# Grouped-query attention with quantized weights, plus a routed low-rank linear branch

A Trainium2 kernel in raw Bass, and a series of changes to it. Each change is traced through the code, then its result is given.

For each of two batches the kernel normalises 1024 tokens, adds a base linear layer and a routed low-rank branch into `Y`, then runs eight units of rotary grouped-query attention whose output projections are also added into `Y`. The tensor engine walks the list `STEPS` in order; its results go to the banks of `ring`, to `turned_ps` and to `O_ps`, and operands are split into a high and a low part for three-product matmuls. The scalar, vector, gpsimd and sync engines walk the same list, and `behind` decides in which entry of the loop each step is served, from a modelled clock and a delay. Semaphore counts, most of them numbered by position in `STEPS`, order the engines: `take_ring` and `take_turned` guard PSUM reuse, `pt_low` releases split tiles, and `Seen` leaves out a wait whose count has already been awaited.

## The inputs

The reference program's inputs, by name, type and shape:

~~~text
L0_attn_hidden_states: float32 [2, 1024, 512]
L0_attn_scales_q: float32 [4, 4096]
L0_attn_scales_k: float32 [4, 1024]
L0_attn_scales_v: float32 [4, 1024]
L0_attn_scales_o: float32 [32, 512]
L0_attn_qw_q: int32 [512, 4096]
L0_attn_qw_k: int32 [512, 1024]
L0_attn_qw_v: int32 [512, 1024]
L0_attn_qw_o: int32 [4096, 512]
L0_ffn_W_base: float32 [512, 512]
L0_ffn_b_base: float32 [512]
L0_ffn_W_router: float32 [8, 512]
L0_ffn_A_stack: float32 [8, 16, 512]
L0_ffn_B_stack: float32 [8, 512, 16]
~~~

## The kernel

This version passes the check below. Parts that the changes do not touch are left out, as marked.

~~~python
import concourse.bass as bass
from concourse import mybir
from contextlib import ExitStack
import numpy as np
P = 128
BATCH, TOKENS, HID = 2, 1024, 512
NT = TOKENS // P
KT = HID // P
HALF = 512
NKV, REP = 8, 4
NEXP, RANK = 8, 16
ER = NEXP * RANK
AR = ER + NEXP
ZERO = 8.0
EPS = 1e-5
SCALING = 2.0
MASKED = -3.0e38
UNITS = BATCH * NKV
RING, TURNS = 4, 3
WEIGHT_SPAN = 125.0
WEIGHTS = ["k", "q0", "v", "q1", "q2", "q3", "o0", "o1", "o2", "o3"]
INPUTS = ["k", "q0", "v", "q1", "q2", "q3"]
PREPARED = ["o0", "o1", "q0", "k", "v", "o2", "o3", "q1", "q2", "q3"]
EARLY = "F S T T S T V T S V S V F V F F F F F F F"
LATE = "T T T S V T S V T F V T S V T V T S V T V F V V F F F F F F"
LAST = "T F T T V F V T V T V S T V S T V S T V S V V V F F F F F F"
def fillers(u, last):
    q = lambda h, c: ("project", u, f"q{h}", c)
    out = lambda p, c: [("output", u, p, 4 * c + t) for t in range(4)]
    parts = [[q(1, 0)], [q(1, 1)], [q(2, 0)], [q(2, 1)], [q(3, 0)] + out(0, 0), [q(3, 1)] + out(0, 1), [],
             out(1, 0)]
    if last:
        return parts, out(1, 1)
    n = u + 1
    parts[6] = [("project", n, "q0", 0)]
    parts[7] = [("project", n, "k", 0), ("project", n, "k", 1), ("project", n, "q0", 1)] + parts[7]
    return parts, [("project", n, "v", 0), ("project", n, "v", 1)] + out(1, 1)
def unit(u, last):
    parts, tail = fillers(u, last)
    steps = [("turn_v", u, 0), ("turn_v", u, 1)]
    for h in range(REP):
        for c, pattern in ((0, EARLY), (1, LATE if h + 1 < REP else LAST)):
            n = 4 * (c + 1)
            if c == 0:
                scores = [("scores", u, h, i) for i in range(4, 8)]
            elif h + 1 < REP:
                scores = [("scores", u, h + 1, i) for i in range(4)]
            else:
                scores = [] if last else [("scores", u + 1, 0, i) for i in range(4)]
            of = {"T": [("turn", u, h, c, j) for j in range(n)], "V": [("values", u, h, c, j) for j in range(n)],
                  "S": scores, "F": list(parts[2 * h + c])}
            for letter in pattern.split():
                if of[letter]:
                    steps.append(of[letter].pop(0))
            assert not any(of.values()), (h, c, of)
    return steps + tail
def tensor_order():
    steps = []
    for b in range(BATCH):
        u = b * NKV
        steps += [("turn_x", b, 0)]
        for t in range(NT):
            if t + 1 < NT:
                steps.append(("turn_x", b, t + 1))
            steps.append(("linear", b, t))
        steps += [("project", u, "k", 0), ("project", u, "k", 1), ("project", u, "q0", 0), ("project", u, "q0", 1)]
        steps += [("turn_hidden", b, 0), ("turn_hidden", b, 1)]
        steps += [("lowrank", b, 0), ("lowrank", b, 1), ("project", u, "v", 0), ("project", u, "v", 1),
                  ("lowrank", b, 2), ("lowrank", b, 3)]
        steps += [("scores", u, 0, i) for i in range(4)]
        for g in range(NKV):
            steps += unit(u + g, g == NKV - 1)
    return steps
def weight_order():
    order = {-1: [(0, w) for w in INPUTS]}
    for u in range(UNITS):
        order[u] = [(u, w) if w[0] == "o" else (u + 1, w) for w in PREPARED if w[0] == "o" or u + 1 < UNITS]
    return order
def length(step):
    kind = step[0]
    if kind == "scores":
        return 0.18 * (step[3] + 1)
    return {"project": 2.8, "values": 0.7, "output": 1.4, "linear": 4.5, "lowrank": 1.4}.get(kind, 0.44)
def begins(steps):
    at, t, rotated, acted = [], 0.0, {}, {}
    for s in steps:
        if s[0] == "scores":
            t = max(t, rotated[s[1], f"q{s[2]}", s[3] // 4], *(rotated[s[1], "k", c] for c in range(s[3] // 4 + 1)))
        elif s[0] == "turn":
            t = max([t] + [acted[s[1], s[2], 4 * s[3] + q] for q in range(4)])
        at.append(t)
        t += length(s)
        if s[0] == "project":
            rotated[s[1:]] = t + 6.0
        elif s[0] == "scores":
            acted[s[1:]] = t + 2.6
    return at + [t]
def behind(steps, us, *kinds):
    at = begins(steps)
    due, n = [[] for _ in at], 0
    for k, s in enumerate(steps):
        if s[0] in kinds:
            while n < len(steps) and at[n] < at[k] + length(s) + us:
                n += 1
            due[n].append(s)
    return due
def weights_due(steps, us):
    at = begins(steps)
    began = [at[steps.index(("turn_v", u, 0))] for u in range(UNITS)]
    due = [[] for _ in at]
    for u in range(UNITS):
        weights = weight_order()[u]
        for k, w in enumerate(weights):
            t = began[u] + WEIGHT_SPAN * k / len(weights) + us
            due[sum(x < t for x in at[:-1])].append(w)
    return due
def ring_places(steps):
    size = {"project": 1, "output": 1, "linear": 2, "lowrank": 2}
    held, places, at = [None] * RING, {}, 0
    for s in steps:
        if s[0] == "scores":
            n = 1 if s[3] < 4 else 2
        elif s[0] in size:
            n = size[s[0]]
        else:
            continue
        if at + n > RING:
            at = 0
        places[s] = (at, n, [x for x in dict.fromkeys(held[at:at + n]) if x])
        held[at:at + n] = [s] * n
        at = (at + n) % RING
    return places
class Seen:
    def __init__(self):
        self.known = {}
    def new(self, sem, value):
        if value <= self.known.get(sem.num, 0):
            return False
        self.known[sem.num] = value
        return True
def build_program(nc, x, scales_q, scales_k, scales_v, scales_o, qw_q, qw_k, qw_v, qw_o,
                  w_base_t, b_base, ar_t, b_t, rope_cos, rope_sin, eye, mask, expert_ids, out):
    f32, f32r, bf16 = mybir.dt.float32, mybir.dt.float32r, mybir.dt.bfloat16
    i32, u32 = mybir.dt.int32, mybir.dt.uint32
    ALU, ACT, AX = mybir.AluOpType, mybir.ActivationFunctionType, mybir.AxisListType
    STEPS = tensor_order()
    PLACES = ring_places(STEPS)
    def numbers(*kinds):
        return {s: n + 1 for n, s in enumerate(s for s in STEPS if s[0] in kinds)}
    TURNED = ("turn", "turn_v", "turn_x", "turn_hidden")
    ring_number = numbers("project", "scores", "output", "linear", "lowrank")
    turn_number = numbers(*TURNED)
    score_number = {s[1:]: n for s, n in numbers("scores").items()}
    read_number = numbers("output", "linear", "lowrank")
    rope_number = {s[1:]: n + 1 for n, s in enumerate(s for s in STEPS if s[0] == "project" and s[2] != "v")}
    value_number = {s[1:]: n + 1 for n, s in enumerate(s for s in STEPS if s[0] == "project" and s[2] == "v")}
    head_number = {s[1:4]: n + 1 for n, s in enumerate(s for s in STEPS if s[0] == "values" and s[4] == 4 * s[3] + 3)}
    weight_number = {uw: n for n, uw in enumerate(uw for of in weight_order().values() for uw in of)}
    columns = {"k": (qw_k, scales_k, 1, 0), "v": (qw_v, scales_v, 1, 0)}
    columns |= {f"q{h}": (qw_q, scales_q, REP, h) for h in range(REP)}
    ctx = ExitStack()
    with ctx:
        def sb(name, shape, dt=f32):
            return ctx.enter_context(nc.sbuf_tensor(name, shape, dt))
        def sem(name):
            return ctx.enter_context(nc.semaphore(name))
        xnT_high = sb("xnT_high", [P, KT, TOKENS], f32r)
        xnT_low = sb("xnT_low", [P, KT, TOKENS], f32r)
        Y = sb("Y", [P, NT, HID])
        W_high = sb("W_high", [P, len(WEIGHTS), HID], f32r)
        W_low = sb("W_low", [P, len(WEIGHTS), HID], f32r)
        K_high = sb("K_high", [P, TOKENS], f32r)
        K_low = sb("K_low", [P, TOKENS], f32r)
# ... lines 174 to 178 left out
        probs = sb("probs", [P, prob_at[NT]])
        PT_high = sb("PT_high", [P, TURNS, HALF], f32r)
        PT_low = sb("PT_low", [P, TURNS, HALF], f32r)
        ctx_high = sb("ctx_high", [P, REP, TOKENS], f32r)
        ctx_low = sb("ctx_low", [P, REP, TOKENS], f32r)
        cos_sb = sb("cos_sb", [P, TOKENS])
        sin_sb = sb("sin_sb", [P, TOKENS])
# ... lines 186 to 206 left out
        best_at = sb("best_at", [P, NT, 8], u32)
        best_id = sb("best_id", [P, NT, 8])
        column = sb("column", [P, 2, NT])
        router = sb("router", [P, NT, NEXP])
        lin_high = ctx_high[:, :, :].rearrange("p a b -> p (a b)")
        lin_low = ctx_low[:, :, :].rearrange("p a b -> p (a b)")
        LIN = {"base": (0, KT * HID), "ar": (KT * HID, KT * AR), "b": (KT * HID + KT * AR, HID)}
        lin_bias = KT * HID + KT * AR + HID
        lin_raw = probs[:, 2 * HID:2 * HID + lin_bias]
        bias_raw = R_sb[0:1, :]
        xn = probs[:, 0:2 * HID].rearrange("p (n h) -> p n h", n=2)
        hidden = probs[:, 3 * NT * P:4 * NT * P]
        hT_high = PT_high[:, 0:2, :].rearrange("p a b -> p (a b)").rearrange("p (t n) -> p t n", t=NT)
        hT_low = PT_low[:, 0:2, :].rearrange("p a b -> p (a b)").rearrange("p (t n) -> p t n", t=NT)
        VT = probs[:, prob_at[4]:prob_at[4] + TOKENS]
        ring = ctx.enter_context(nc.psum_tensor("ring", [P, RING, HALF], f32))
        turned_ps = [ctx.enter_context(nc.psum_tensor(f"turned{n}", [P, HALF], f32)) for n in range(TURNS)]
        O_ps = ctx.enter_context(nc.psum_tensor("O_ps", [P, HALF], f32))
        row_sums = nc.dram_tensor("row_sums", (4, 1, HALF), f32, kind="Internal").ap()
        ring_full = sem("ring_full")
        turned = sem("turned")
        o_full = sem("o_full")
        negmax_ready = sem("negmax_ready")
        pt_low = sem("pt_low")
        ring_read = sem("ring_read")
        rinv_ready = sem("rinv_ready")
# ... lines 233 to 261 left out
        def weight_source(u, w):
            g = u % NKV
            if w[0] == "o":
                h = g * REP + int(w[1])
                return qw_o[h * P:(h + 1) * P, :], scales_o[h:h + 1, :].to_broadcast([P, HID])
            q, s, rep, h = columns[w]
# ... lines 268 to 270 left out
        def half(c):
            return slice(c * HALF, (c + 1) * HALF)
        def place(step):
            at, n, _ = PLACES[step]
            return ring[:, at, :] if n == 1 else ring[:, at:at + n, :]
        def score_place(u, h, i):
            at = PLACES["scores", u, h, i][0]
            return ring[:, :, :].rearrange("p a b -> p (a b)")[:, at * HALF:at * HALF + (i + 1) * P]
        def turned_place(step):
            return turned_ps[(turn_number[step] - 1) % TURNS]
# ... lines 281 to 296 left out
        out_tiles = out.rearrange("b (t p) h -> b p t h", p=P)
        last_add = {(b, c): read_number["output", b * NKV + NKV - 1, 1, 4 * c + 3]
                    for b in range(BATCH) for c in range(2)}
        block = ctx.enter_context(nc.Block())
        @block.sync
        def _(sp):
            seen = Seen()
            def load_weight(u, w):
                n = weight_number[u, w]
                if n >= 2:
                    if seen.new(w_done, n - 1):
                        sp.wait_ge(w_done, n - 1)
                src, scales = weight_source(u, w)
                dst, sdst = raw[:, n % 2, :], scl[:, n % 2, :]
                if w[0] != "o":
                    dst = dst.rearrange("p (k n) -> p k n", k=KT)
                    sdst = sdst.rearrange("p (k n) -> p k n", k=KT)
                sp.dma_start(dst, src).then_inc(w_loaded[n % 2], 16)
                sp.dma_start(sdst, scales).then_inc(w_loaded[n % 2], 16)
            def spread(u, h, c):
                n = head_number[u, h, c]
                slot = row_sums[n % 4]
                if seen.new(rinv_ready, n):
                    sp.wait_ge(rinv_ready, n)
                if n > 4:
                    if seen.new(r_loaded, 16 * (n - 4)):
                        sp.wait_ge(r_loaded, 16 * (n - 4))
                sp.dma_start(slot.rearrange("a (t p) -> p (a t)", p=P),
                             rinv[:, 4 * c:4 * c + 4], allow_slow_non_contiguous=True).then_inc(r_stored, 16)
                if seen.new(r_stored, 16 * n):
                    sp.wait_ge(r_stored, 16 * n)
                if n > 1:
                    if seen.new(ctx_made, n - 1):
                        sp.wait_ge(ctx_made, n - 1)
                sp.dma_start(R_sb[:, :], slot.to_broadcast([P, HALF])).then_inc(r_loaded, 16)
            def load_x(b, c):
                if b:
                    if seen.new(stored, 16 * (2 * (b - 1) + c + 1)):
                        sp.wait_ge(stored, 16 * (2 * (b - 1) + c + 1))
                tiles = slice(4 * c, 4 * c + 4)
                sp.dma_start(Y[:, tiles, :], x_tiles[b][:, tiles, :]).then_inc(x_loaded, 16)
            def store_y(b, c):
                if seen.new(ring_read, last_add[b, c]):
                    sp.wait_ge(ring_read, last_add[b, c])
                tiles = slice(4 * c, 4 * c + 4)
                sp.dma_start(out_tiles[b][:, tiles, :], Y[:, tiles, :]).then_inc(stored, 16)
            load_x(0, 0)
            sp.dma_start(ident[:, :], eye).then_inc(const_loaded, 16)
            load_x(0, 1)
            for dst, src in ((ctx_f[:, 0:P], mask), (ids[:, :], expert_ids), (cos_sb[:, :], rope_cos),
                             (sin_sb[:, :], rope_sin)):
                sp.dma_start(dst, src).then_inc(const_loaded, 16)
            weights, sums = weights_due(STEPS, -8.0), behind(STEPS, 1.0, "turn")
            outputs = behind(STEPS, 0.8, "output")
            for u, w in weight_order()[-1]:
                load_weight(u, w)
            for n in range(len(STEPS) + 1):
                for _, u, h, c, j in sums[n]:
                    if j == 0:
                        spread(u, h, c)
                for u, w in weights[n]:
                    load_weight(u, w)
                for _, u, p, t in outputs[n]:
                    if u % NKV == NKV - 1 and p == 1 and t % 4 == 3:
                        store_y(u // NKV, t // 4)
                        if u + 1 < UNITS:
                            load_x((u + 1) // NKV, t // 4)
            if seen.new(stored, 16 * 2 * BATCH):
                sp.wait_ge(stored, 16 * 2 * BATCH)
        @block.gpsimd
        def _(pool):
            seen = Seen()
            own_count = [0]
            def own(instruction):
                instruction.then_inc(pool_own, 1)
                own_count[0] += 1
                if seen.new(pool_own, own_count[0]):
                    pool.wait_ge(pool_own, own_count[0])
            def scale_weight(u, w):
                n = weight_number[u, w]
                if seen.new(w_loaded[n % 2], 32 * (n // 2 + 1)):
                    pool.wait_ge(w_loaded[n % 2], 32 * (n // 2 + 1))
                as_float = raw[:, n % 2, :].bitcast(f32)
                own(nc.gpsimd.tensor_scalar(as_float, raw[:, n % 2, :], -ZERO, 1.0, ALU.add, ALU.mult))
                own(nc.gpsimd.tensor_tensor(out=scl[:, n % 2, :], in0=as_float, in1=scl[:, n % 2, :], op=ALU.mult))
            def split_weight(u, w):
                n, slot = weight_number[u, w], WEIGHTS.index(w)
                own(nc.gpsimd.tensor_scalar(W_high[:, slot, :], scl[:, n % 2, :], 0.0, 1.0, ALU.add, ALU.mult))
                nc.gpsimd.tensor_tensor(out=W_low[:, slot, :], in0=scl[:, n % 2, :],
                                        in1=W_high[:, slot, :].bitcast(f32), op=ALU.subtract).then_inc(w_done, 1)
            def rope_add(u, w, c):
                n = rope_number[u, w, c]
                if seen.new(rope_terms, n):
                    pool.wait_ge(rope_terms, n)
                nc.gpsimd.tensor_tensor(out=rope_a[:, n % 2, :], in0=rope_a[:, n % 2, :], in1=rope_b[:, n % 2, :],
                                        op=ALU.add).then_inc(rope_sum, 1)
            def rope_low(u, w, c):
                n = rope_number[u, w, c]
                if seen.new(rope_high_done, n):
                    pool.wait_ge(rope_high_done, n)
                high, low = (K_high, K_low) if w == "k" else (Q_high, Q_low)
                nc.gpsimd.tensor_tensor(out=low[:, half(c)], in0=rope_a[:, n % 2, :],
                                        in1=high[:, half(c)].bitcast(f32), op=ALU.subtract).then_inc(rope_done, 1)
            def context_low(u, h, c):
                if seen.new(ctx_high_done, head_number[u, h, c]):
                    pool.wait_ge(ctx_high_done, head_number[u, h, c])
                nc.gpsimd.tensor_tensor(out=ctx_low[:, h, half(c)], in0=ctx_f[:, :],
                                        in1=ctx_high[:, h, half(c)].bitcast(f32),
                                        op=ALU.subtract).then_inc(ctx_done, 1)
            weights, splits = weights_due(STEPS, 0.0), weights_due(STEPS, 4.0)
            rotated, rotated_high = behind(STEPS, 2.6, "project"), behind(STEPS, 4.7, "project")
            divided = behind(STEPS, 1.9, "values")
            for u, w in weight_order()[-1]:
                scale_weight(u, w)
                split_weight(u, w)
            for n in range(len(STEPS) + 1):
                for _, u, w, c in rotated_high[n]:
                    if w != "v":
                        rope_low(u, w, c)
                for _, u, w, c in rotated[n]:
                    if w != "v":
                        rope_add(u, w, c)
                for _, u, h, c, j in divided[n]:
                    if j == 4 * c + 3:
                        context_low(u, h, c)
                for u, w in splits[n]:
                    split_weight(u, w)
                for u, w in weights[n]:
                    scale_weight(u, w)
        @block.scalar
        def _(act):
            seen = Seen()
            def copy(dst, src):
                return nc.scalar.activation(dst, src, ACT.Copy)
            def linear_weights(b):
                if b:
                    need = ring_number["output", b * NKV - 1, 1, NT - 1]
                    if seen.new(ring_full, need):
                        act.wait_ge(ring_full, need)
                for name, src in (("base", w_base_t), ("ar", ar_t), ("b", b_t)):
                    at, n = LIN[name]
                    dst = lin_raw[:, at:at + n]
                    if name != "b":
                        src, dst = src.rearrange("(k p) n -> p k n", p=P), dst.rearrange("p (k n) -> p k n", k=KT)
                    act.dma_start(dst, src).then_inc(lin_loaded, 16)
                act.dma_start(bias_raw, b_base).then_inc(lin_loaded, 16)
                if seen.new(lin_loaded, 64 * (b + 1)):
                    act.wait_ge(lin_loaded, 64 * (b + 1))
                for at, size in LIN.values():
                    copy(lin_high[:, at:at + size], lin_raw[:, at:at + size]).then_inc(lin_high_done, 1)
                copy(lin_high[0:1, lin_bias:lin_bias + HID], bias_raw).then_inc(lin_high_done, 1)
            def root(b, c):
                if seen.new(var_ready, 2 * b + c + 1):
                    act.wait_ge(var_ready, 2 * b + c + 1)
                tiles = slice(4 * c, 4 * c + 4)
                nc.scalar.activation(rstd[:, tiles], var[:, tiles], ACT.Sqrt).then_inc(sqrt_done, 1)
            def route_exps(b):
                if seen.new(logits_ready, b + 1):
                    act.wait_ge(logits_ready, b + 1)
                nc.scalar.activation(route[:, 1, :, :], route[:, 0, :, :], ACT.Exp).then_inc(route_exp, 1)
# ... lines 457 to 467 left out
            def value_copy(u, w, c):
                need = ring_number["project", u, w, c]
                if seen.new(ring_full, need):
                    act.wait_ge(ring_full, need)
                copy(VT[:, half(c)], place(("project", u, w, c))).then_inc(v_copied, 1)
            def rope_high(u, w, c):
                n = rope_number[u, w, c]
                if seen.new(rope_sum, n):
                    act.wait_ge(rope_sum, n)
                copy((K_high if w == "k" else Q_high)[:, half(c)], rope_a[:, n % 2, :]).then_inc(rope_high_done, 1)
            def context_high(u, h, c):
                if seen.new(ctx_made, head_number[u, h, c]):
                    act.wait_ge(ctx_made, head_number[u, h, c])
                copy(ctx_high[:, h, half(c)], ctx_f[:, :]).then_inc(ctx_high_done, 1)
            turned_now, scored = behind(STEPS, 0.1, *TURNED), behind(STEPS, 1.1, "scores")
            projected, rotated = behind(STEPS, 0.1, "project"), behind(STEPS, 4.0, "project")
            divided, routed = behind(STEPS, 1.2, "values"), behind(STEPS, 0.2, "linear")
            for n in range(len(STEPS) + 1):
                for _, b, t in routed[n]:
                    if t == NT - 1:
                        route_exps(b)
                for s in turned_now[n]:
                    high(*s)
                for _, u, h, i in scored[n]:
                    exps(u, h, i)
                for _, u, w, c in projected[n]:
                    if w == "v":
                        value_copy(u, w, c)
                for _, u, w, c in rotated[n]:
                    if w != "v":
                        rope_high(u, w, c)
                for _, u, h, c, j in divided[n]:
                    if j == 4 * c + 3:
                        context_high(u, h, c)
                if n < len(STEPS) and STEPS[n][0] == "turn_x" and STEPS[n][2] == 0:
                    b = STEPS[n][1]
                    linear_weights(b)
                    root(b, 0)
                    root(b, 1)
        @block.vector
        def _(dve):
            seen = Seen()
            own_count = [0]
            def own(instruction):
                instruction.then_inc(dve_own, 1)
                own_count[0] += 1
                if seen.new(dve_own, own_count[0]):
                    dve.wait_ge(dve_own, own_count[0])
            def linear_weights_low(b):
                done = 4 * b
                for n, (at, size) in enumerate(LIN.values()):
                    if seen.new(lin_high_done, done + n + 1):
                        dve.wait_ge(lin_high_done, done + n + 1)
                    nc.vector.tensor_tensor(out=lin_low[:, at:at + size], in0=lin_raw[:, at:at + size],
                                            in1=lin_high[:, at:at + size].bitcast(f32), op=ALU.subtract)
                if seen.new(lin_high_done, done + 4):
                    dve.wait_ge(lin_high_done, done + 4)
                at = slice(lin_bias, lin_bias + HID)
                nc.vector.tensor_tensor(out=lin_low[0:1, at], in0=bias_raw, in1=lin_high[0:1, at].bitcast(f32),
                                        op=ALU.subtract).then_inc(lin_done, 1)
            def norm_stats(b, c):
                if seen.new(x_loaded, 16 * (2 * b + c + 1)):
                    dve.wait_ge(x_loaded, 16 * (2 * b + c + 1))
                tiles = range(4 * c, 4 * c + 4)
                cut = slice(4 * c, 4 * c + 4)
                for t in tiles:
                    last = nc.vector.bn_stats(stats[:, t, :], Y[:, t, :])
                own(last)
                for t in tiles:
                    last = nc.vector.bn_aggr(mv[:, t, :], stats[:, t, :])
                own(last)
                nc.vector.tensor_scalar_add(var[:, cut], mv[:, cut, 1], EPS).then_inc(var_ready, 1)
            def norm_scale(b, c):
                cut = slice(4 * c, 4 * c + 4)
                if seen.new(sqrt_done, 2 * b + c + 1):
                    dve.wait_ge(sqrt_done, 2 * b + c + 1)
                own(nc.vector.reciprocal(rstd[:, cut], rstd[:, cut]))
                own(nc.vector.tensor_tensor(out=newton[:, cut], in0=rstd[:, cut], in1=rstd[:, cut], op=ALU.mult))
                own(nc.vector.tensor_tensor(out=newton[:, cut], in0=newton[:, cut], in1=var[:, cut], op=ALU.mult))
                own(nc.vector.tensor_scalar(newton[:, cut], newton[:, cut], -0.5, 1.5, ALU.mult, ALU.add))
                own(nc.vector.tensor_tensor(out=rstd[:, cut], in0=rstd[:, cut], in1=newton[:, cut], op=ALU.mult))
            def normalise(b, t):
                if t >= 2:
                    need = turn_number["turn_x", b, t - 2]
                    if seen.new(turned, need):
                        dve.wait_ge(turned, need)
                nc.vector.tensor_scalar(xn[:, t % 2, :], Y[:, t, :], mv[:, t, 0:1], rstd[:, t:t + 1],
                                        ALU.subtract, ALU.mult).then_inc(xn_ready, 1)
            def low(*step):
                if seen.new(pt_high, turn_number[step]):
                    dve.wait_ge(pt_high, turn_number[step])
                high, dst, src = split_of(step)
                nc.vector.tensor_tensor(out=dst, in0=src, in1=high.bitcast(f32), op=ALU.subtract).then_inc(pt_low, 1)
            def linear_read(b, t):
                step = ("linear", b, t)
                if seen.new(ring_full, ring_number[step]):
                    dve.wait_ge(ring_full, ring_number[step])
                ps = place(step)
                nc.vector.tensor_tensor(out=Y[:, t, :], in0=ps[:, 0, :], in1=Y[:, t, :], op=ALU.add)
                nc.vector.tensor_copy(hidden[:, t * ER:(t + 1) * ER], ps[:, 1, 0:ER])
                nc.vector.tensor_copy(router[:, t, :], ps[:, 1, ER:AR]).then_inc(ring_read, 1)
            def routing_logits(b):
                logits = route[:, 0, :, :]
                need = read_number["linear", b, NT - 1]
                if seen.new(ring_read, need):
                    dve.wait_ge(ring_read, need)
                own(nc.vector.tensor_reduce(column[:, 0, :], router[:, :, :], op=ALU.max, axis=AX.X))
                nc.vector.tensor_tensor(out=logits, in0=router[:, :, :], in1=by_tile(column[:, 0, :]),
                                        op=ALU.subtract).then_inc(logits_ready, 1)
            def by_tile(ap):
                return ap.unsqueeze(2).to_broadcast([P, NT, NEXP])
            def over_tiles(ap):
                return ap.unsqueeze(1).to_broadcast([P, NT, NEXP])
            def routing(b):
                probs_e, one_hot, combine = route[:, 1, :, :], route[:, 2, :, :], route[:, 3, :, :]
                if seen.new(route_exp, b + 1):
                    dve.wait_ge(route_exp, b + 1)
                own(nc.vector.tensor_reduce(column[:, 0, :], probs_e, op=ALU.add, axis=AX.X))
                own(nc.vector.reciprocal(column[:, 0, :], column[:, 0, :]))
                own(nc.vector.tensor_tensor(out=probs_e, in0=probs_e, in1=by_tile(column[:, 0, :]), op=ALU.mult))
                for t in range(NT):
                    last = nc.vector.max(best[:, t, :], route[:, 1, t, :])
                own(last)
                for t in range(NT):
                    last = nc.vector.max_index(best_at[:, t, :], best[:, t, :], route[:, 1, t, :])
                own(last)
                own(nc.vector.tensor_copy(best_id[:, :, :], best_at[:, :, :]))
                own(nc.vector.tensor_tensor(out=column[:, 0, :], in0=best[:, :, 0], in1=best[:, :, 1], op=ALU.add))
                own(nc.vector.reciprocal(column[:, 0, :], column[:, 0, :]))
                for n in range(2):
                    own(nc.vector.tensor_tensor(out=column[:, 1, :], in0=best[:, :, n], in1=column[:, 0, :],
                                                op=ALU.mult))
                    own(nc.vector.tensor_scalar(column[:, 1, :], column[:, 1, :], SCALING, None, ALU.mult))
                    own(nc.vector.tensor_tensor(out=one_hot, in0=over_tiles(ids[:, :]),
                                                in1=by_tile(best_id[:, :, n]), op=ALU.is_equal))
                    dst = combine if n == 0 else one_hot
                    own(nc.vector.tensor_tensor(out=dst, in0=one_hot, in1=by_tile(column[:, 1, :]), op=ALU.mult))
                own(nc.vector.tensor_tensor(out=combine, in0=combine, in1=one_hot, op=ALU.add))
                h = hidden.rearrange("p (e r) -> p e r", r=RANK)
                nc.vector.tensor_tensor(
                    out=h, in0=h, in1=combine.rearrange("p t e -> p (t e)").unsqueeze(2)
                    .to_broadcast([P, NT * NEXP, RANK]), op=ALU.mult).then_inc(hidden_ready, 1)
            def lowrank_read(b, n):
                step = ("lowrank", b, n)
                if seen.new(ring_full, ring_number[step]):
                    dve.wait_ge(ring_full, ring_number[step])
                nc.vector.tensor_tensor(out=Y[:, 2 * n:2 * n + 2, :], in0=place(step),
                                        in1=Y[:, 2 * n:2 * n + 2, :], op=ALU.add).then_inc(ring_read, 1)
            def terms(u, w, c):
                n = rope_number[u, w, c]
                step = ("project", u, w, c)
                if seen.new(ring_full, ring_number[step]):
                    dve.wait_ge(ring_full, ring_number[step])
                if n > 2:
                    if seen.new(rope_done, n - 2):
# ... lines 623 to 628 left out
            def row_max(u, h, i):
                need = ring_number["scores", u, h, i]
                if seen.new(ring_full, need):
                    dve.wait_ge(ring_full, need)
                nc.vector.tensor_reduce(negmax[:, i:i + 1], score_place(u, h, i), op=ALU.max, axis=AX.X,
                                        negate=True).then_inc(negmax_ready, 1)
            def row_sums_inverted(u, h, c):
                n = head_number[u, h, c]
                need = max(score_number[u, h, 4 * c + q] for q in range(4))
                if seen.new(ring_acted, need):
                    dve.wait_ge(ring_acted, need)
# ... lines 640 to 654 left out
            def add(u, p, t):
                step = ("output", u, p, t)
                if seen.new(ring_full, ring_number[step]):
                    dve.wait_ge(ring_full, ring_number[step])
                nc.vector.tensor_tensor(out=Y[:, t, :], in0=place(step), in1=Y[:, t, :],
                                        op=ALU.add).then_inc(ring_read, 1)
            if seen.new(const_loaded, 80):
                dve.wait_ge(const_loaded, 80)
            nc.vector.tensor_copy(mask_b[:, :], ctx_f[:, 0:P])
            nc.vector.memset(ones_r[:, :].bitcast(f32), 1.0)
            nc.vector.tensor_copy(ident_b[:, :], ident[:, :]).then_inc(consts_ready, 1)
            turned_now, scored = behind(STEPS, 0.8, *TURNED), behind(STEPS, 0.1, "scores")
            summed, finished = behind(STEPS, 0.9, "turn"), behind(STEPS, 0.3, "values")
            others = behind(STEPS, 0.0, "project", "output", "linear", "lowrank")
            for n in range(len(STEPS) + 1):
                for s in turned_now[n]:
                    low(*s)
                    if s[0] == "turn_x" and s[2] + 2 < NT:
                        normalise(s[1], s[2] + 2)
                for _, u, h, i in scored[n]:
                    row_max(u, h, i)
                for _, u, h, c, j in summed[n]:
                    if j == 0:
                        row_sums_inverted(u, h, c)
                for _, u, h, c, j in finished[n]:
                    if j == 4 * c + 3:
                        norm(u, h, c)
                for kind, u, *of in others[n]:
                    if kind == "output":
                        add(u, *of)
                    elif kind == "project":
                        if of[0] != "v":
                            terms(u, *of)
                    elif kind == "lowrank":
                        lowrank_read(u, *of)
                    else:
                        linear_read(u, *of)
                        if of[0] == NT - 1:
                            routing_logits(u)
                            routing(u)
                if n < len(STEPS) and STEPS[n][0] == "turn_x" and STEPS[n][2] == 0:
                    b = STEPS[n][1]
                    norm_stats(b, 0)
                    norm_scale(b, 0)
                    normalise(b, 0)
                    normalise(b, 1)
                    norm_stats(b, 1)
                    norm_scale(b, 1)
                    linear_weights_low(b)
        @block.tensor
        def _(pe):
            seen = Seen()
            def product(dst, pairs, start=True, stop=True):
                terms = [t for (lh, ll), (rh, rl) in pairs for t in ((lh, rh), (lh, rl), (ll, rh))]
                for n, (lhs, rhs) in enumerate(terms):
                    mm = nc.tensor.matmul(dst, lhs, rhs, start=start and n == 0, stop=stop and n == len(terms) - 1)
                return mm
            def both(high, low, *at):
                return high[at], low[at]
            def lin(name, lo=0, hi=None):
                at, size = LIN[name]
                hi = size if hi is None else hi
                return lin_high[:, at + lo:at + hi], lin_low[:, at + lo:at + hi]
            def take_ring(step):
                for before in PLACES[step][2]:
                    if before[0] == "scores":
                        need = score_number[before[1:]]
                        if seen.new(ring_acted, need):
                            pe.wait_ge(ring_acted, need)
                    elif before[0] == "project" and before[2] == "v":
                        need = value_number[before[1:]]
                        if seen.new(v_copied, need):
                            pe.wait_ge(v_copied, need)
                    elif before[0] == "project":
                        need = rope_number[before[1:]]
                        if seen.new(rope_terms, need):
                            pe.wait_ge(rope_terms, need)
                    else:
                        need = read_number[before]
                        if seen.new(ring_read, need):
                            pe.wait_ge(ring_read, need)
            def take_turned(step):
                if turn_number[step] > TURNS:
                    need = turn_number[step] - TURNS
                    if seen.new(pt_low, need):
                        pe.wait_ge(pt_low, need)
            def has_turned(*step):
                if seen.new(pt_low, turn_number[step]):
                    pe.wait_ge(pt_low, turn_number[step])
            def turn_x(b, t):
                if seen.new(xn_ready, b * NT + t + 1):
                    pe.wait_ge(xn_ready, b * NT + t + 1)
                take_turned(("turn_x", b, t))
                for k in range(KT):
                    mm = nc.tensor.transpose(turned_place(("turn_x", b, t))[:, k * P:(k + 1) * P],
                                             xn[:, t % 2, k * P:(k + 1) * P], ident[:, :])
                mm.then_inc(turned, 1)
            def linear(b, t):
                step = ("linear", b, t)
                has_turned("turn_x", b, t)
                if seen.new(lin_done, b + 1):
                    pe.wait_ge(lin_done, b + 1)
# ... lines 757 to 765 left out
            def turn_hidden(b, n):
# ... lines 767 to 773 left out
                mm.then_inc(turned, 1)
            def lowrank(b, n):
                step = ("lowrank", b, n)
                has_turned("turn_hidden", b, n // 2)
                take_ring(step)
                for t in (2 * n, 2 * n + 1):
                    mm = product(place(step)[:, t % 2, :], [(both(hT_high, hT_low, slice(None), t), lin("b"))])
                mm.then_inc(ring_full, 1)
            def project(u, w, c):
                step = ("project", u, w, c)
                if seen.new(w_done, weight_number[u, w] + 1):
# ... lines 785 to 790 left out
            def turn_v(u, n):
# ... lines 792 to 799 left out
                mm.then_inc(turned, 1)
            def scores(u, h, i):
                step = ("scores", u, h, i)
                for c in range(i // 4 + 1):
# ... lines 804 to 818 left out
                mm.then_inc(ring_full, 1)
            def turn(u, h, c, j):
                step = ("turn", u, h, c, j)
                need = max(score_number[u, h, 4 * c + q] for q in range(4))
# ... lines 823 to 830 left out
            def values(u, h, c, j):
                has_turned("turn", u, h, c, j)
                if j == 0:
                    has_turned("turn_v", u, 0)
                    has_turned("turn_v", u, 1)
                    n = head_number[u, h, c]
                    if n > 1:
                        if seen.new(ctx_made, n - 1):
                            pe.wait_ge(ctx_made, n - 1)
                last = j == 4 * c + 3
                at = slice(max(0, j - 4 * c) * P, HALF)
                mm = product(O_ps[:, at], [(both(V_high, V_low, slice(None), j),
                                            both(PT_high, PT_low, slice(None), j % TURNS, at))],
                             start=j == 0, stop=last)
                if last:
                    mm.then_inc(o_full, 1)
            def output(u, p, t):
                step = ("output", u, p, t)
                heads = (2 * p, 2 * p + 1)
# ... lines 850 to 889 left out
def kernel(**inputs):
# ... lines 891 to 894 left out
    arrays = {
# ... lines 896 to 905 left out
        "expert_ids": np.tile(np.arange(NEXP, dtype=np.float32), (P, 1)),
# ... lines 907 to 909 left out
    args = [nc.dram_tensor(n, v.shape, mybir.dt.from_np(v.dtype), kind="ExternalInput").ap() for n, v in arrays.items()]
    out = nc.dram_tensor("out", (BATCH, TOKENS, HID), mybir.dt.float32, kind="ExternalOutput").ap()
# ... lines 912 to 915 left out
~~~

## The check

Each version is built for the chip and then run in the instruction-level simulator with its race detector on. The run must end, and the outputs must be finite and agree with the reference within bounds. A version can fail by a data race (a PSUM bank conflict among them), a semaphore race, a deadlock, NaN or inf, wrong values, a read of memory that it has not written, or a refusal by the build. The simulator fills memory that was never written with NaN and refuses most reads of bytes that still belong to an earlier tile.

## Change 1, to the kernel above

~~~diff
--- before.py
+++ after.py
@@ -16,14 +16,14 @@
 SCALING = 2.0
 MASKED = -3.0e38
 UNITS = BATCH * NKV
-RING, TURNS = 4, 3
+RING, TURNS = 5, 2
 WEIGHT_SPAN = 125.0
 WEIGHTS = ["k", "q0", "v", "q1", "q2", "q3", "o0", "o1", "o2", "o3"]
 INPUTS = ["k", "q0", "v", "q1", "q2", "q3"]
 PREPARED = ["o0", "o1", "q0", "k", "v", "o2", "o3", "q1", "q2", "q3"]
-EARLY = "F S T T S T V T S V S V F V F F F F F F F"
-LATE = "T T T S V T S V T F V T S V T V T S V T V F V V F F F F F F"
-LAST = "T F T T V F V T V T V S T V S T V S T V S V V V F F F F F F"
+EARLY = "F S T T S V T S V T S V F V F F F F F F F"
+LATE = "T T S V T S V T F V T S V T V T S V T V F V F F F F F F"
+LAST = "T F T V F T V T V S T V T S V T S V T S V V F F F F F F F"
 def fillers(u, last):
     q = lambda h, c: ("project", u, f"q{h}", c)
     out = lambda p, c: [("output", u, p, 4 * c + t) for t in range(4)]
@@ -216,8 +216,8 @@
         bias_raw = R_sb[0:1, :]
         xn = probs[:, 0:2 * HID].rearrange("p (n h) -> p n h", n=2)
         hidden = probs[:, 3 * NT * P:4 * NT * P]
-        hT_high = PT_high[:, 0:2, :].rearrange("p a b -> p (a b)").rearrange("p (t n) -> p t n", t=NT)
-        hT_low = PT_low[:, 0:2, :].rearrange("p a b -> p (a b)").rearrange("p (t n) -> p t n", t=NT)
+        hT_high = PT_high[:, :, :].rearrange("p a b -> p (a b)").rearrange("p (t n) -> p t n", t=NT)
+        hT_low = PT_low[:, :, :].rearrange("p a b -> p (a b)").rearrange("p (t n) -> p t n", t=NT)
         VT = probs[:, prob_at[4]:prob_at[4] + TOKENS]
         ring = ctx.enter_context(nc.psum_tensor("ring", [P, RING, HALF], f32))
         turned_ps = [ctx.enter_context(nc.psum_tensor(f"turned{n}", [P, HALF], f32)) for n in range(TURNS)]
~~~

The change sets `RING` to 5 and `TURNS` to 2, reorders the letters of `EARLY`, `LATE` and `LAST`, and builds `hT_high` and `hT_low` from all of `PT_high` and `PT_low`. Two things are to be checked: whether every wait in `take_ring` can be met in the order in which `act` and `dve` serve the steps, and whether each `PT_high`/`PT_low` slot is rewritten only after `values` has read it.

`behind` with a delay of zero or more lists a service in an entry after its own step, so of the tensor engine's steps, entries up to n on `act` and `dve` await none but those before n. The delay of `others` is 0.0, so `terms`, `add`, `linear_read` and `lowrank_read` fall in the very next entry. `value_copy` has 0.1 µs, and at least one whole step separates a "v" projection from the taker of its bank. `exps` has 1.1 µs; the closest taker of a scores bank is i = 6 after i = 4, with two turns (0.88), i = 5 (1.08), a `values` (0.7) and a turn (0.44) between, 3.1 µs. The `rope_done` wait in `terms` concerns the rotation two back, whose projection ended at least 5.6 µs earlier, against delays of 4.0 on `act` and 4.7 on gpsimd. Every holder is therefore served no later than its taker's entry, and every wait can be met.

Keeping only T and V, `EARLY` reads T T V T V T V V, and `LATE` and `LAST` continue that alternation to eight. Turn j follows `values` j - 2, the last reader of slot `j % 2`, and each half ends with V. Since MATMULs complete in program order, the `turned` increment for tile j comes after that read. `hT_high` and `hT_low` span 2 * 512 = 8 * 128 columns.

Verdict: it passes the check.

Result: the version passed the check.

## Change 2, on top of change 1

~~~diff
--- before.py
+++ after.py
@@ -100,7 +100,7 @@
     due, n = [[] for _ in at], 0
     for k, s in enumerate(steps):
         if s[0] in kinds:
-            while n < len(steps) and at[n] < at[k] + length(s) + us:
+            while n < len(steps) and at[n] < at[k + 1] + us:
                 n += 1
             due[n].append(s)
     return due
@@ -347,7 +347,7 @@
                              (sin_sb[:, :], rope_sin)):
                 sp.dma_start(dst, src).then_inc(const_loaded, 16)
             weights, sums = weights_due(STEPS, -8.0), behind(STEPS, 1.0, "turn")
-            outputs = behind(STEPS, 0.8, "output")
+            outputs, rows = behind(STEPS, 0.8, "output"), behind(STEPS, -6.0, "turn_x")
             for u, w in weight_order()[-1]:
                 load_weight(u, w)
             for n in range(len(STEPS) + 1):
~~~

The change makes `behind` count from the modelled start of the following step, `at[k + 1]`, and computes a list `rows` for `turn_x` on the sync engine. Two things are to be checked: whether on `act` and `dve` no wait precedes work that its own signal depends on, and whether the sync engine's DMAs and waits keep their order and counts with `rows` defined.

`at[k + 1]` differs from `at[k] + length(s)` only where `begins` raises `t`. After the last scores step of `EARLY` come two `values`, 1.4 µs, while turn 0 of the second half needs 2.6 µs; so in heads 0, 1 and 3 that turn starts 1.2 µs later, and nothing else is raised. What moves is the service of the first half's last `values` step. `norm`, 0.3 µs after the start of turn 0, falls in the next entry, ahead of the second half's `values` 0, which waits for `ctx_made`. `context_high` keeps its larger delay of 1.2. In units 7 and 15 the step after turn 0 is an output over heads 2 and 3, but everything ahead of `context_high` on `act` still concerns steps before that output. All non-negative delays still list a service behind its own step. From i = 4 to i = 6 of the scores there remain 3.1 µs against 1.1 for `exps`. No wait stands ahead of work that its signal needs.

On `sp`, `behind` only builds a list, and no loop reads `rows`. The steps after turn 0 and after each output are not raised, so `sums` and `outputs` keep their entries. Five constant loads still give 80, four `load_x` give `x_loaded` 64, and four `store_y` give `stored` 64.

Verdict: it passes the check.

Result: the version passed the check.

## Change 3, on top of change 1

~~~diff
--- before.py
+++ after.py
@@ -665,8 +665,17 @@
             nc.vector.tensor_copy(ident_b[:, :], ident[:, :]).then_inc(consts_ready, 1)
             turned_now, scored = behind(STEPS, 0.8, *TURNED), behind(STEPS, 0.1, "scores")
             summed, finished = behind(STEPS, 0.9, "turn"), behind(STEPS, 0.3, "values")
-            others = behind(STEPS, 0.0, "project", "output", "linear", "lowrank")
+            others = behind(STEPS, 0.1, "project", "output", "linear", "lowrank")
             for n in range(len(STEPS) + 1):
+                if n < len(STEPS) and STEPS[n][0] == "turn_x" and STEPS[n][2] == 0:
+                    b = STEPS[n][1]
+                    norm_stats(b, 0)
+                    norm_scale(b, 0)
+                    normalise(b, 0)
+                    normalise(b, 1)
+                    norm_stats(b, 1)
+                    norm_scale(b, 1)
+                    linear_weights_low(b)
                 for s in turned_now[n]:
                     low(*s)
                     if s[0] == "turn_x" and s[2] + 2 < NT:
~~~

The change adds a normalisation block at the head of the vector loop body, beside the one at its end, and raises the delay of `others` to 0.1. Two things are to be checked: whether the `x_loaded` waits in `norm_stats` depend on no `add` later in the vector program, and whether `rstd`, `xn` and `xn_ready` agree with what `turn_x` reads.

`norm_stats(1, 1)` waits for `x_loaded` 64, which needs `load_x(1, 1)`. `sp` issues that after `store_y(0, 1)`, which waits for the `ring_read` count of `add(7, 1, 7)`. That output directly precedes `("turn_x", 1, 0)`, whose modelled start is the output's end; with a delay of 0.1 the `add` falls one entry beyond it. The new block at the head of the `turn_x` entry would thus wait for an `add` behind it on `dve`. This circle lies in the second batch.

In entry 0 the block runs at head and end. The first pass raises `xn_ready` to 2, and `turn_x(0, 0)`, waiting for 1, reads `xn[:, 0, :]` in four transposes. In the second pass `norm_scale` takes the reciprocal of a finished `rstd`, and `normalise(0, 0)` writes `xn[:, 0, :]` again. Its `if t >= 2` skips the `turned` wait, so nothing orders this write to `probs` behind the transposes. `xn_ready` then reaches 3 without tile 2, which `turn_x(0, 2)` awaits. Being in batch 0, the race is met before the circle.

Verdict: it fails with a data race.

Result: the version failed with a data race.

~~~text
RaceCondition: Single-core race (core 0)
WRITE(probs) without proper synchronization with prior op READ(probs) which is PE instruction #1, but this WRITE is only synchronized with PE instructions through #0.
Prior Instruction I-12125 :  PE Matmult wait:S[xn_ready]>=1 out=[dt.float32@turned0_set:[[512, 128], [1, 128]]] in=[dt.float32@ident_set:[[128, 128], [1, 128]], dt.float32@probs_set:[[4608, 128], [1, 128]]] start_tensor_calc=True stop_tensor_calc=True is_transpose=True tile_size=(128, 128) tile_position=(0, 0) 
[cut]
~~~

## Change 4, on top of change 1

This one passes the check and is taken as given; a later change starts from it.

~~~diff
--- before.py
+++ after.py
@@ -148,12 +148,13 @@
     def numbers(*kinds):
         return {s: n + 1 for n, s in enumerate(s for s in STEPS if s[0] in kinds)}
     TURNED = ("turn", "turn_v", "turn_x", "turn_hidden")
-    ring_number = numbers("project", "scores", "output", "linear", "lowrank")
+    ring_number = numbers("project", "scores", "output", "linear", "lowrank", "spread")
     turn_number = numbers(*TURNED)
     score_number = {s[1:]: n for s, n in numbers("scores").items()}
     read_number = numbers("output", "linear", "lowrank")
     rope_number = {s[1:]: n + 1 for n, s in enumerate(s for s in STEPS if s[0] == "project" and s[2] != "v")}
     value_number = {s[1:]: n + 1 for n, s in enumerate(s for s in STEPS if s[0] == "project" and s[2] == "v")}
+    head_spread = {n + 1: s for n, s in enumerate(s for s in STEPS if s[0] == "spread")}
     head_number = {s[1:4]: n + 1 for n, s in enumerate(s for s in STEPS if s[0] == "values" and s[4] == 4 * s[3] + 3)}
     weight_number = {uw: n for n, uw in enumerate(uw for of in weight_order().values() for uw in of)}
     columns = {"k": (qw_k, scales_k, 1, 0), "v": (qw_v, scales_v, 1, 0)}
@@ -216,8 +217,8 @@
         bias_raw = R_sb[0:1, :]
         xn = probs[:, 0:2 * HID].rearrange("p (n h) -> p n h", n=2)
         hidden = probs[:, 3 * NT * P:4 * NT * P]
-        hT_high = PT_high[:, :, :].rearrange("p a b -> p (a b)").rearrange("p (t n) -> p t n", t=NT)
-        hT_low = PT_low[:, :, :].rearrange("p a b -> p (a b)").rearrange("p (t n) -> p t n", t=NT)
+        hT_high = PT_high[:, 0:2, :].rearrange("p a b -> p (a b)").rearrange("p (t n) -> p t n", t=NT)
+        hT_low = PT_low[:, 0:2, :].rearrange("p a b -> p (a b)").rearrange("p (t n) -> p t n", t=NT)
         VT = probs[:, prob_at[4]:prob_at[4] + TOKENS]
         ring = ctx.enter_context(nc.psum_tensor("ring", [P, RING, HALF], f32))
         turned_ps = [ctx.enter_context(nc.psum_tensor(f"turned{n}", [P, HALF], f32)) for n in range(TURNS)]
~~~

## Change 5, on top of change 1

~~~diff
--- before.py
+++ after.py
@@ -406,9 +406,6 @@
             weights, splits = weights_due(STEPS, 0.0), weights_due(STEPS, 4.0)
             rotated, rotated_high = behind(STEPS, 2.6, "project"), behind(STEPS, 4.7, "project")
             divided = behind(STEPS, 1.9, "values")
-            for u, w in weight_order()[-1]:
-                scale_weight(u, w)
-                split_weight(u, w)
             for n in range(len(STEPS) + 1):
                 for _, u, w, c in rotated_high[n]:
                     if w != "v":
@@ -483,6 +480,11 @@
             projected, rotated = behind(STEPS, 0.1, "project"), behind(STEPS, 4.0, "project")
             divided, routed = behind(STEPS, 1.2, "values"), behind(STEPS, 0.2, "linear")
             for n in range(len(STEPS) + 1):
+                if n < len(STEPS) and STEPS[n][0] == "turn_x" and STEPS[n][2] == 0:
+                    b = STEPS[n][1]
+                    linear_weights(b)
+                    root(b, 0)
+                    root(b, 1)
                 for _, b, t in routed[n]:
                     if t == NT - 1:
                         route_exps(b)
~~~

The change removes the gpsimd loop over `weight_order()[-1]` and adds calls of `linear_weights` and `root` at the head of the scalar loop body, beside those at its end. Two things are to be checked: whether each copy out of `lin_raw` waits for the DMAs that fill it, and whether `scale_weight` and `split_weight` run for every weight, so that `w_done` reaches each awaited count.

Entry 0 of the scalar loop now calls `linear_weights(0)` twice. Each call adds 4 * 16 = 64 to `lin_loaded` and asks for a wait at 64. The first call emits it; for the second, `seen` already holds 64, so its four DMAs, which lead to 128, are followed by no wait. `linear_weights_low(0)` on `dve` is released by `lin_high_done` 1, given by the first call's copy. It reads `lin_raw` in `probs`, while the second call's load of `w_base_t` writes the same columns, with nothing between them.

`weights_due` walks `range(UNITS)` and never key -1, so with the gpsimd loop gone weights 0 to 5 are neither scaled nor split. `sp` stops at weight 2, which waits for `w_done` 1, and the first `project` waits for the same count. The first `split_weight` left is that of `o0`, behind `rope_add` of that very projection. This is a deadlock, but it closes only after the eight `linear` steps. The x tiles and constants are loaded ahead of the weights, so the race in entry 0 is met first.

Verdict: it fails with a data race.

Result: the version failed with a data race.

~~~text
RaceCondition: Single-core race (core 0)
READ(probs) without proper synchronization with prior op WRITE(probs) that updates lin_loaded to 80, but this READ only waited on lin_loaded >= 64. The prior op is SDMA packets on HWDGE queue of Activation (qActDynamicHW) engines 0,1,2,3,4,5,6,7,8,9,10,11,12,13,14,15 (#4 on engine 0).
Prior Instruction I-3458 : ACT DMACopy out=[dt.float32@probs_set+1024:[[4608, 128], [512, 4], [1, 512]]] in=[dt.float32@in_w_base_t_set:[[512, 128], [65536, 4], [1, 512]]] queue=qActDynamicHW mode=Copy oob_is_err=True cce_op=AluOpType.bypass single_packet=False ant_dge_precooked=True  update:S[lin_loaded]+=16
[cut]
~~~

## Change 6, on top of change 2

~~~diff
--- before.py
+++ after.py
@@ -1,6 +1,7 @@
 import concourse.bass as bass
 from concourse import mybir
 from contextlib import ExitStack
+import itertools
 import numpy as np
 P = 128
 BATCH, TOKENS, HID = 2, 1024, 512
@@ -21,9 +22,8 @@
 WEIGHTS = ["k", "q0", "v", "q1", "q2", "q3", "o0", "o1", "o2", "o3"]
 INPUTS = ["k", "q0", "v", "q1", "q2", "q3"]
 PREPARED = ["o0", "o1", "q0", "k", "v", "o2", "o3", "q1", "q2", "q3"]
-EARLY = "F S T T S V T S V T S V F V F F F F F F F"
-LATE = "T T S V T S V T F V T S V T V T S V T V F V F F F F F F"
-LAST = "T F T V F T V T V S T V T S V T S V T S V V F F F F F F F"
+EARLY = "T T S V T F S V T F V S V S F F F F F F F"
+LATE = "T T F V T S V T S V T F V T S V T S V T F V F V F F F F F F F"
 def fillers(u, last):
     q = lambda h, c: ("project", u, f"q{h}", c)
     out = lambda p, c: [("output", u, p, 4 * c + t) for t in range(4)]
@@ -39,7 +39,7 @@
     parts, tail = fillers(u, last)
     steps = [("turn_v", u, 0), ("turn_v", u, 1)]
     for h in range(REP):
-        for c, pattern in ((0, EARLY), (1, LATE if h + 1 < REP else LAST)):
+        for c, pattern in ((0, EARLY), (1, LATE)):
             n = 4 * (c + 1)
             if c == 0:
                 scores = [("scores", u, h, i) for i in range(4, 8)]
@@ -82,19 +82,7 @@
         return 0.18 * (step[3] + 1)
     return {"project": 2.8, "values": 0.7, "output": 1.4, "linear": 4.5, "lowrank": 1.4}.get(kind, 0.44)
 def begins(steps):
-    at, t, rotated, acted = [], 0.0, {}, {}
-    for s in steps:
-        if s[0] == "scores":
-            t = max(t, rotated[s[1], f"q{s[2]}", s[3] // 4], *(rotated[s[1], "k", c] for c in range(s[3] // 4 + 1)))
-        elif s[0] == "turn":
-            t = max([t] + [acted[s[1], s[2], 4 * s[3] + q] for q in range(4)])
-        at.append(t)
-        t += length(s)
-        if s[0] == "project":
-            rotated[s[1:]] = t + 6.0
-        elif s[0] == "scores":
-            acted[s[1:]] = t + 2.6
-    return at + [t]
+    return [0.0, *itertools.accumulate(length(s) for s in steps)]
 def behind(steps, us, *kinds):
     at = begins(steps)
     due, n = [[] for _ in at], 0
@@ -108,10 +96,9 @@
     at = begins(steps)
     began = [at[steps.index(("turn_v", u, 0))] for u in range(UNITS)]
     due = [[] for _ in at]
-    for u in range(UNITS):
-        weights = weight_order()[u]
+    for u, weights in weight_order().items():
         for k, w in enumerate(weights):
-            t = began[u] + WEIGHT_SPAN * k / len(weights) + us
+            t = -1.0 if u < 0 else began[u] + WEIGHT_SPAN * k / len(weights) + us
             due[sum(x < t for x in at[:-1])].append(w)
     return due
 def ring_places(steps):
@@ -348,9 +335,11 @@
                 sp.dma_start(dst, src).then_inc(const_loaded, 16)
             weights, sums = weights_due(STEPS, -8.0), behind(STEPS, 1.0, "turn")
             outputs, rows = behind(STEPS, 0.8, "output"), behind(STEPS, -6.0, "turn_x")
-            for u, w in weight_order()[-1]:
-                load_weight(u, w)
             for n in range(len(STEPS) + 1):
+                for _, b, t in rows[n]:
+                    if b and t == 0:
+                        load_x(b, 0)
+                        load_x(b, 1)
                 for _, u, h, c, j in sums[n]:
                     if j == 0:
                         spread(u, h, c)
@@ -359,8 +348,6 @@
                 for _, u, p, t in outputs[n]:
                     if u % NKV == NKV - 1 and p == 1 and t % 4 == 3:
                         store_y(u // NKV, t // 4)
-                        if u + 1 < UNITS:
-                            load_x((u + 1) // NKV, t // 4)
             if seen.new(stored, 16 * 2 * BATCH):
                 sp.wait_ge(stored, 16 * 2 * BATCH)
         @block.gpsimd
@@ -406,9 +393,6 @@
             weights, splits = weights_due(STEPS, 0.0), weights_due(STEPS, 4.0)
             rotated, rotated_high = behind(STEPS, 2.6, "project"), behind(STEPS, 4.7, "project")
             divided = behind(STEPS, 1.9, "values")
-            for u, w in weight_order()[-1]:
-                scale_weight(u, w)
-                split_weight(u, w)
             for n in range(len(STEPS) + 1):
                 for _, u, w, c in rotated_high[n]:
                     if w != "v":
@@ -483,6 +467,11 @@
             projected, rotated = behind(STEPS, 0.1, "project"), behind(STEPS, 4.0, "project")
             divided, routed = behind(STEPS, 1.2, "values"), behind(STEPS, 0.2, "linear")
             for n in range(len(STEPS) + 1):
+                if n < len(STEPS) and STEPS[n][0] == "turn_x" and STEPS[n][2] == 0:
+                    b = STEPS[n][1]
+                    linear_weights(b)
+                    root(b, 0)
+                    root(b, 1)
                 for _, b, t in routed[n]:
                     if t == NT - 1:
                         route_exps(b)
@@ -499,11 +488,6 @@
                 for _, u, h, c, j in divided[n]:
                     if j == 4 * c + 3:
                         context_high(u, h, c)
-                if n < len(STEPS) and STEPS[n][0] == "turn_x" and STEPS[n][2] == 0:
-                    b = STEPS[n][1]
-                    linear_weights(b)
-                    root(b, 0)
-                    root(b, 1)
         @block.vector
         def _(dve):
             seen = Seen()
@@ -665,8 +649,17 @@
             nc.vector.tensor_copy(ident_b[:, :], ident[:, :]).then_inc(consts_ready, 1)
             turned_now, scored = behind(STEPS, 0.8, *TURNED), behind(STEPS, 0.1, "scores")
             summed, finished = behind(STEPS, 0.9, "turn"), behind(STEPS, 0.3, "values")
-            others = behind(STEPS, 0.0, "project", "output", "linear", "lowrank")
+            others = behind(STEPS, 0.1, "project", "output", "linear", "lowrank")
             for n in range(len(STEPS) + 1):
+                if n < len(STEPS) and STEPS[n][0] == "turn_x" and STEPS[n][2] == 0:
+                    b = STEPS[n][1]
+                    norm_stats(b, 0)
+                    norm_scale(b, 0)
+                    normalise(b, 0)
+                    normalise(b, 1)
+                    norm_stats(b, 1)
+                    norm_scale(b, 1)
+                    linear_weights_low(b)
                 for s in turned_now[n]:
                     low(*s)
                     if s[0] == "turn_x" and s[2] + 2 < NT:
@@ -692,15 +685,6 @@
                         if of[0] == NT - 1:
                             routing_logits(u)
                             routing(u)
-                if n < len(STEPS) and STEPS[n][0] == "turn_x" and STEPS[n][2] == 0:
-                    b = STEPS[n][1]
-                    norm_stats(b, 0)
-                    norm_scale(b, 0)
-                    normalise(b, 0)
-                    normalise(b, 1)
-                    norm_stats(b, 1)
-                    norm_scale(b, 1)
-                    linear_weights_low(b)
         @block.tensor
         def _(pe):
             seen = Seen()
~~~

The change simplifies `begins`, rewrites `EARLY` and `LATE`, drops `LAST`, schedules the first weights through `weights_due`, issues later `load_x` calls from `rows`, and moves the per-batch blocks to loop heads. Two things are to be checked: whether `split_weight` reads `scl` only after `scale_weight` has scaled it, and whether each `load_x` wait on `stored` comes after the `store_y` that satisfies it.

`weights_due` now gives every weight under key -1 the time `t = -1.0`, whatever `us` is. `at[0]` is 0.0, so `sum(x < t for x in at[:-1])` is 0, and both `weights` and `splits` on gpsimd hold those six weights in entry 0. The loop body serves `splits[n]` before `weights[n]`, so the engine's first instruction is the `tensor_scalar` of `split_weight(0, "k")`, reading `scl[:, 0, :]`. The wait on `w_loaded` stands only in `scale_weight`. `sp` issues the weight's DMAs after seven loads of x and constants, and gpsimd waits for none of them. `scl` is read before anything has been written to it.

`rows` lists the loads of batch 1 in an entry chosen 6 µs before the end of `("turn_x", 1, 0)`, a step of 0.44 µs. `store_y(0, 1)` is listed 0.8 µs after the output directly before that step. `load_x(1, 0)` waits for `stored` 16 in the same entry ahead of `store_y(0, 0)`, and `load_x(1, 1)` needs 32, which comes from a store behind it too: a deadlock, but only at the loads of batch 1. The read of `scl` opens the gpsimd program and is met first.

Verdict: it reads memory that it has not written, or goes out of bounds.

Result: the version read memory that it had not written, or went out of bounds.

~~~text
RuntimeError: Attempt to read data for sbuf tensor scl (id: 27) accessed memory that's uninitialized
~~~

## Change 7, on top of change 4

~~~diff
--- before.py
+++ after.py
@@ -16,7 +16,7 @@
 SCALING = 2.0
 MASKED = -3.0e38
 UNITS = BATCH * NKV
-RING, TURNS = 5, 2
+RING, TURNS = 4, 3
 WEIGHT_SPAN = 125.0
 WEIGHTS = ["k", "q0", "v", "q1", "q2", "q3", "o0", "o1", "o2", "o3"]
 INPUTS = ["k", "q0", "v", "q1", "q2", "q3"]
@@ -148,13 +148,12 @@
     def numbers(*kinds):
         return {s: n + 1 for n, s in enumerate(s for s in STEPS if s[0] in kinds)}
     TURNED = ("turn", "turn_v", "turn_x", "turn_hidden")
-    ring_number = numbers("project", "scores", "output", "linear", "lowrank", "spread")
+    ring_number = numbers("project", "scores", "output", "linear", "lowrank")
     turn_number = numbers(*TURNED)
     score_number = {s[1:]: n for s, n in numbers("scores").items()}
     read_number = numbers("output", "linear", "lowrank")
     rope_number = {s[1:]: n + 1 for n, s in enumerate(s for s in STEPS if s[0] == "project" and s[2] != "v")}
     value_number = {s[1:]: n + 1 for n, s in enumerate(s for s in STEPS if s[0] == "project" and s[2] == "v")}
-    head_spread = {n + 1: s for n, s in enumerate(s for s in STEPS if s[0] == "spread")}
     head_number = {s[1:4]: n + 1 for n, s in enumerate(s for s in STEPS if s[0] == "values" and s[4] == 4 * s[3] + 3)}
     weight_number = {uw: n for n, uw in enumerate(uw for of in weight_order().values() for uw in of)}
     columns = {"k": (qw_k, scales_k, 1, 0), "v": (qw_v, scales_v, 1, 0)}
~~~

The change returns `RING` to 4 and `TURNS` to 3, keeps the present `EARLY`, `LATE` and `LAST`, and removes the "spread" kind and `head_spread`. Two things are to be checked: whether each of the three `PT_high`/`PT_low` slots keeps its tile until its `values` step has read it, and whether the `take_ring` waits over four banks can all be met in the engines' program orders.

Keeping only T and V, `EARLY` reads T T V T V T V V, and `LATE` and `LAST` extend it to eight tiles. Slot `j % 3` last held tile j - 3. Turn j follows `values` j - 2, so `values` j - 3 is earlier still, and each half ends with V. MATMULs complete in program order, so the `turned` increment for tile j comes after that read. Each slot keeps its tile.

`terms`, `add`, `linear_read` and `lowrank_read` are listed one entry after their step, ahead of any taker. `value_copy`, 0.1 µs behind, has at least one whole step before the taker of its bank: `lowrank` 2 stands between the second "v" projection and `lowrank` 3. `exps` is listed 1.1 µs behind. Takers of scores banks come 2.5 µs or more after, as from i = 0 of unit 0 to the next projection (0.36 + 0.54 + 0.72 + 0.88), with two exceptions.

In head 3 of unit 7 and head 0 of unit 8, i = 4 holds banks 1 and 2, and i = 5 wraps to banks 0 and 1 after two turns, 0.88 µs. `exps` of i = 4 stands in the entry after i = 5, where everything ahead of it on `act` concerns steps before i = 5; its `row_max` is earlier on `dve`. No wait closes a circle.

Verdict: it passes the check.

Result: the version passed the check.
